# A change to a kernel

A Trainium2 kernel in raw Bass. Each change is traced through the code before it is run; then its result is given, and at the end why.

## The inputs

From the reference program:

~~~python
kernel_name = 'mk_conv_preact_d2_conv_nchw1024_r2_9e8e17'
~~~

The reference program's inputs, by name, type and shape:

~~~text
x: float32 [16, 512, 32, 32]
L0_conv_W: float32 [8, 64, 576]
L0_conv_b: float32 [8, 64]
L1_conv_conv1_w: float32 [128, 512]
L1_conv_conv1_b: float32 [128]
L1_conv_bn1_g: float32 [128]
L1_conv_bn1_b: float32 [128]
L1_conv_bn1_m: float32 [128]
L1_conv_bn1_v: float32 [128]
L1_conv_off_w: float32 [18, 128, 3, 3]
L1_conv_off_b: float32 [18]
L1_conv_dconv_w: float32 [128, 128, 3, 3]
L1_conv_dconv_b: float32 [128]
L1_conv_bn2_g: float32 [128]
L1_conv_bn2_b: float32 [128]
L1_conv_bn2_m: float32 [128]
L1_conv_bn2_v: float32 [128]
L1_conv_conv2_w: float32 [512, 128]
L1_conv_conv2_b: float32 [512]
L1_conv_bn3_g: float32 [512]
L1_conv_bn3_b: float32 [512]
L1_conv_bn3_m: float32 [512]
L1_conv_bn3_v: float32 [512]
~~~

## The kernel

This version passes the check below. Parts that the changes do not touch are left out, as marked.

~~~python
import concourse.bass as bass
from concourse import mybir
from contextlib import ExitStack
def build_program(nc, x, w_group, b_group, w_in, w_off, b_off, w_def, w_out, bn, eye, blocks, halves, offset_fold,
                  grid, tables, out):
    f32, f16, i32, u32 = mybir.dt.float32, mybir.dt.float16, mybir.dt.int32, mybir.dt.uint32
    ALU = mybir.AluOpType
    ACT = mybir.ActivationFunctionType
    IMAGES, CHANNELS, HEIGHT, WIDTH = 16, 512, 32, 32
    PIX = HEIGHT * WIDTH
    HALF = PIX // 2
    HROWS = HEIGHT // 2
    QUADS = CHANNELS // 128
    GROUPS = 8
    GIN = CHANNELS // GROUPS
    TAPS = 9
    PITCH = WIDTH + 2
    PLANE = PITCH * (HEIGHT + 2)
    TILES = 9
    ROWS = TILES * 128
    HPLANE = PITCH * (HEIGHT + 3)
    NDX = ROWS + PITCH
    CH = 128
    OFFS = 2 * TAPS
    CHUNKS = 2 * TAPS
    SLOTS = CHUNKS
    SHIFT = 7
    RING = 3
    TBUFS = 3
    PER = 4
    ROW = 4 * CH
    COLS = PIX // GIN
    XBUFS = 3
    CYCLE = 6
    EPS = 1e-5
    ctx = ExitStack()
    with ctx:
        def sb(name, shape, dt):
            return ctx.enter_context(nc.sbuf_tensor("sb_" + name, shape, dt))
        def sem(name):
            return ctx.enter_context(nc.semaphore(name))
        xc = sb("xc", [128, QUADS, PIX], f32)
        xl = sb("xl", [128, XBUFS, GROUPS, HALF], f32)
        split1 = sb("split1", [128, GROUPS, PLANE], f16)
        wg = sb("wg", [128, GROUPS, TAPS, 2 * GIN], f16)
        conv_sb = sb("conv_sb", [128, 2, PIX], f32)
        norm1 = sb("norm1", [128, PIX], f32)
        diff = sb("diff", [128, NDX + 2 * ROWS], f32)
        h_sb = sb("h_sb", [128, HPLANE], f32)
        h_split = sb("h_split", [128, 2, HPLANE], f16)
        table_sb = sb("table_sb", [128, TBUFS, ROW], f32)
        rows = sb("rows", [128, RING * PER, ROW], f32)
        val = sb("val", [128, 2, PER * CH], f32)
        valT = sb("valT", [128, 2, HALF], f32)
        w1 = sb("w1", [128, GROUPS * CH], f32)
        w1_norm = sb("w1_norm", [128, GROUPS * CH], f32)
        wo = sb("wo", [128, TAPS, 64], f16)
        wd = sb("wd", [128, TAPS * CH], f32)
        w2 = sb("w2", [128, QUADS * 128], f32)
        mid = sb("mid", [128, 2, HALF], f32)
        res = sb("res", [128, 2, HALF], f32)
        eye_sb = sb("eye_sb", [128, 128], f32)
        blocks_sb = sb("blocks_sb", [128, 128], f32)
        halves_sb = sb("halves_sb", [128, 128], f32)
        ofold_sb = sb("ofold_sb", [128, 2 * OFFS], f32)
        grid_sb = sb("grid_sb", [128, 8 * OFFS], f32)
        bias0 = sb("bias0", [128, QUADS], f32)
        bias_off = sb("bias_off", [128, 1], f32)
        eps_sb = sb("eps_sb", [128, 1], f32)
        warm = sb("warm", [128, 2], f32)
        bn_sb = sb("bn_sb", [128, 2 + GROUPS, 5], f32)
        bn_s = sb("bn_s", [128, 2 + GROUPS], f32)
        bn_t = sb("bn_t", [128, 2 + GROUPS], f32)
        bn_tmp = sb("bn_tmp", [128, 2 + GROUPS], f32)
        raw2 = sb("raw2", [128, 2, 6], f32)
        sums1 = sb("sums1", [128, 2, QUADS], f32)
        mv2 = sb("mv2", [128, GROUPS, 2], f32)
        gs1 = sb("gs1", [128, 6, QUADS], f32)
        gs2 = sb("gs2", [128, 6, GROUPS], f32)
        h_bias = sb("h_bias", [128, 1], f32)
        pos = sb("pos", [128, 8 * OFFS], f32)
        posi = sb("posi", [128, 8 * OFFS], i32)
        posf = sb("posf", [128, 8 * OFFS], f32)
        posg = sb("posg", [128, 8 * OFFS], f32)
        frac = sb("frac", [128, 2, 8, TAPS, 2], f32)
        ridx = sb("ridx", [128, 2, 8, TAPS], i32)
        dx, dy, dxy = diff[:, 0:NDX], diff[:, NDX:NDX + ROWS], diff[:, NDX + ROWS:NDX + 2 * ROWS]
        offs_sb = w1_norm[:, 0:HALF]
        raw_wg = rows[:, :, :].rearrange("p a b -> p (a b)")[:, 0:GROUPS * TAPS * GIN]
        raw_wo = diff[:, 0:TAPS * OFFS]
        banks = [ctx.enter_context(nc.psum_tensor(f"bank{n}", [128, 512], f32)) for n in range(8)]
        pair_ps = banks[0:2]
        shuf_ps = (banks[2], banks[5])
        small_ps = banks[3]
        stat1_ps = small_ps[:, 0:2 * QUADS]
        stat2_ps = small_ps[:, 2 * QUADS:2 * QUADS + 2 * GROUPS]
        shift_ps = small_ps[:, 32:33]
        offT_ps = small_ps[:, 64:64 + 8 * OFFS]
        valT_ps = banks[4]
        def_ps = banks[6]
        out_ps = banks[7]
        blocks_in = sem("blocks_in")
        wg_in = [sem(f"wg_in{q}") for q in range(QUADS)]
        wo_in = sem("wo_in")
        consts_in = sem("consts_in")
        pool_passed = sem("pool_passed")
        dve_passed = sem("dve_passed")
        pe_passed = sem("pe_passed")
        sp_passed = sem("sp_passed")
        zeroed = sem("zeroed")
        table_loaded = sem("table_loaded")
        w_high = sem("w_high")
        w_rounded = sem("w_rounded")
        w_low = sem("w_low")
        bn_chain = sem("bn_chain")
        bn_sqrt = sem("bn_sqrt")
        xc_loaded = [sem(f"xc_loaded{q}") for q in range(QUADS)]
        xl_loaded = [sem(f"xl_loaded{q}") for q in range(QUADS)]
        sums_done = sem("sums_done")
        mean1_done = sem("mean1_done")
        read1_done = sem("read1_done")
        chain1 = sem("chain1")
        var1_done = sem("var1_done")
        root1_done = sem("root1_done")
        scale1_done = sem("scale1_done")
        norm1_done = sem("norm1_done")
        low1_done = sem("low1_done")
        stats2_done = sem("stats2_done")
        agg2_chain = sem("agg2_chain")
        mean2_done = sem("mean2_done")
        read2_done = sem("read2_done")
        square2 = sem("square2")
        recip2 = sem("recip2")
        var2_done = sem("var2_done")
        root2_done = sem("root2_done")
        scale2_done = sem("scale2_done")
        w1_done = sem("w1_done")
        shift_done = sem("shift_done")
        bias_done = sem("bias_done")
        conv_done = sem("conv_done")
        conv_out = sem("conv_out")
        shuf_done = sem("shuf_done")
        mid_done = sem("mid_done")
        in_done = sem("in_done")
        h_done = sem("h_done")
        h_high = sem("h_high")
        h_low = sem("h_low")
        diff_done = sem("diff_done")
        tile_done = sem("tile_done")
        tile_out = sem("tile_out")
        tile_stored = [sem(f"tile_stored{n}") for n in range(TBUFS)]
        off_done = sem("off_done")
        off_out = sem("off_out")
        offT_done = sem("offT_done")
        pos_chain = sem("pos_chain")
        pos_done = sem("pos_done")
        gathered = [[sem(f"gathered{n}_{i}") for i in range(PER)] for n in range(RING)]
        lerp_y = sem("lerp_y")
        val_done = sem("val_done")
        valT_done = sem("valT_done")
        val_out = sem("val_out")
        def_done = sem("def_done")
        d_out = sem("d_out")
        out_done = sem("out_done")
        relu_done = sem("relu_done")
        sum_done = sem("sum_done")
        stored = [sem(f"stored{q}") for q in range(QUADS)]
        N_CONSTS = 11
        POOL_GROUPS = 4
        def count(per, image, n):
            total = image * per + n
            return max(total, 0) if isinstance(image, int) else total
        def landed(image, c):
            return count(16 * CHUNKS // RING, image, 16 * (c // RING + 1))
        def run(eng, step):
            for t in (-2, -1, 0, 1):
                step(t, t % CYCLE, t >= 1, t >= 0, t >= -1, True)
            with eng.Fori(0, (IMAGES - 4) // CYCLE) as j:
                for k in range(2, 2 + CYCLE):
                    step(CYCLE * j + k, k % CYCLE, True, True, True, True)
            step(IMAGES - 2, (IMAGES - 2) % CYCLE, True, True, True, False)
            step(IMAGES - 1, (IMAGES - 1) % CYCLE, True, True, False, False)
            step(IMAGES, IMAGES % CYCLE, True, False, False, False)
        CONV_FIRST = {3: 7, 4: 8, 5: 9, 6: 10, 7: 11, 8: 13, 9: 14, 12: 1, 13: 3}
        CONV_THEN = {2: 6, 7: 12, 9: 15, 11: 0, 12: 2, 16: 4, 17: 5}
        NEXT_CONV = 11
        BATCH_NORMS = 12
        WEIGHTS = {10: 1, 12: 2, 14: 3}
        SHUFFLE = {5: (1, 0), 6: (1, 1), 8: (2, 0), 9: (2, 1), 10: (3, 0), 11: (3, 1), 15: (0, 0), 16: (0, 1)}
        NEXT_SHUFFLE = 12
        FIRST_SHUFFLE = 15
        STATS = {2: 0, 7: 1, 10: 2, 12: 3}
        PARTS2 = (slice(0, 6), slice(6, 8))
        OUT_CONV = {9: 0, 10: 1, 11: 2, 12: 3, 13: 4, 14: 5, 15: 6, 16: 7}
        STORE = {11: 0, 13: 1, 15: 2, 17: 3}
        RELOAD = {12: 0, 14: 1, 16: 2}
        RELOAD_LAST = 4
        LOAD_X, LOAD_X_LATE = {14: 0, 17: 1}, {1: 2, 2: 3}
        MEAN2, VAR2, ROOT2, SCALE2 = (11, 13), (11, 13), (11, 13), (12, 14)
        W1 = {13: (0, 1, 2), 14: (3,)}
        IN_CONV = {14: (0, 1), 15: (2, 3)}
        SHIFT_SLOT = 15
        H_SLOT = 16
        OFFSET = {17: 0, 0: 1, 1: 2, 2: 3}
        TABLE = {0: (1, 3), 1: (1, 3), 2: (0, 1, 3), 3: (1, 3)}
        TRANSPOSE_OFFSETS, COORDINATES = 3, 4
        SUMS = {0: 0, 2: 1, 4: 2, 5: 3}
        MEAN1, VAR1, ROOT1, SCALE1 = 6, 7, 7, 8
        APPLY = {8: 0, 10: 1, 12: 2, 14: 3}
        def tile_at(s, place):
            if place not in TABLE.get(s, ()):
                return None
            return sum(len(TABLE[r]) for r in TABLE if r < s) + TABLE[s].index(place)
        def out_bank(g, last):
            return pair_ps[0] if last and g % 2 else out_ps
        def plane(ap, row, col, nrows):
            v = ap[:, row * PITCH:(row + nrows) * PITCH]
            return v.rearrange("p (r c) -> p r c", c=PITCH)[:, :, col:col + WIDTH]
        def chunk_at(s, lag, t, tail, b):
            v = s - SHIFT - lag
            if v >= 0:
                return (t, 0, v) if b else (None, 0, 0)
            return (t - 1, 1, v + CHUNKS) if tail and v + CHUNKS >= 0 else (None, 0, 0)
        block = ctx.enter_context(nc.Block())
        @block.sync
        def _(sp):
            def load_weights():
                sp.dma_start(blocks_sb[:, :], blocks).then_inc(blocks_in, 16)
                for q in range(QUADS):
                    cols = slice(2 * q * TAPS * GIN, (2 * q + 2) * TAPS * GIN)
                    for rows_of in (slice(0, 64), slice(64, 128)):
                        sp.dma_start(raw_wg[rows_of, cols], w_group[:, cols]).then_inc(wg_in[q], 16)
            def load_constants():
                sp.wait_ge(zeroed, 1)
                for dst, src in ((halves_sb[:, :], halves), (bias0[:, :], b_group), (bn_sb[:, :, :], bn),
                                 (w1[:, :], w_in), (bias_off[0:OFFS, :], b_off),
                                 (bias_off[64:64 + OFFS, :], b_off), (eye_sb[:, :], eye),
                                 (ofold_sb[:, :], offset_fold), (grid_sb[:, :], grid), (wd[:, :], w_def),
                                 (w2[:, :], w_out)):
                    sp.dma_start(dst, src).then_inc(consts_in, 16)
                sp.dma_start(raw_wo, w_off).then_inc(wo_in, 16)
            def step(t, u, tail, b, a2, a1):
                nxt, new = t + 1, t + 2
                def load_shuffled(image, buf, q):
                    for half in (0, 1):
                        src = x[bass.ds(image, 1), q, :, half * HALF:(half + 1) * HALF]
                        sp.dma_start(xl[64 * half:64 * half + 64, buf, 2 * q:2 * q + 2, :],
                                     src.rearrange("a (e c) n -> (a c) e n", e=2)).then_inc(xl_loaded[q], 16)
                def load_x(image, q):
                    sp.wait_ge(norm1_done, count(3 * QUADS, image, 3 * (q + 1 - QUADS)))
                    sp.dma_start(xc[:, q, :], x[bass.ds(image, 1), q].rearrange("a p n -> (a p) n"))\
                      .then_inc(xc_loaded[q], 16)
                if a1 and not a2:
                    for q in range(QUADS):
                        load_x(new, q)
                if a1 and not a2:
                    load_weights()
                    load_constants()
                    for q in range(QUADS - 1):
                        load_shuffled(new, (u + 2) % XBUFS, q)
                for s in range(SLOTS):
                    for m in [tile_at(s, place) for place in TABLE.get(s, ())] if b else ():
                        sp.wait_ge(tile_out, count(TILES, t, m + 1))
                        sp.dma_start(tables[u % 2][m * 128:(m + 1) * 128, :], table_sb[:, m % TBUFS, :])\
                          .then_inc(tile_stored[m % TBUFS], 16)
                    if a1 and new + 1 < IMAGES and s in LOAD_X:
                        load_x(new + 1, LOAD_X[s])
                    if a1 and a2 and s in LOAD_X_LATE:
                        load_x(new, LOAD_X_LATE[s])
                    if tail and s in STORE:
                        q = STORE[s]
                        sp.wait_ge(sum_done, count(GROUPS, t - 1, 2 * q + 2))
                        if q == 0:
                            sp.sem_inc(sp_passed, 1)
                        for half in (0, 1):
                            dst = out[bass.ds(t - 1, 1), q, :, half * HALF:(half + 1) * HALF]
                            sp.dma_start(dst.rearrange("a (e c) n -> (a c) e n", e=2),
                                         xl[64 * half:64 * half + 64, (u - 1) % XBUFS, 2 * q:2 * q + 2, :])\
                              .then_inc(stored[q], 16)
                    if a1 and a2 and s in RELOAD:
                        q = RELOAD[s]
                        if tail:
                            sp.wait_ge(stored[q], count(32, t - 1, 32))
                        else:
                            sp.wait_ge(mid_done, count(2 * QUADS, nxt, 2 * q + 2))
                        load_shuffled(new, (u + 2) % XBUFS, q)
                    if a2 and s == RELOAD_LAST:
                        q = QUADS - 1
                        if isinstance(t, int) and t < 2:
                            sp.wait_ge(mid_done, count(2 * QUADS, t, 2 * QUADS))
                        else:
                            sp.wait_ge(stored[q], count(32, t - 2, 32))
                        load_shuffled(nxt, (u + 1) % XBUFS, q)
# ... lines 294 to 298 left out
        def _(pool):
            def step(t, u, tail, b, a2, a1):
                if not b:
                    return
                pool.wait_ge(pos_done, count(1, t, 1))
                for n in range(TBUFS):
                    pool.wait_ge(tile_stored[n], count(16 * TILES // TBUFS, t, 16 * TILES // TBUFS))
                for c in range(CHUNKS):
                    half, k = divmod(c, TAPS)
                    pool.wait_ge(val_done, count(CHUNKS, t, c - RING + 1))
                    pool.sem_inc(pool_passed, 1)
                    for i in range(PER):
                        if i == 2:
                            pool.wait_ge(valT_done, count(CHUNKS, t, c - 2))
                            pool.sem_inc(pool_passed, 1)
                        pool.indirect_dma_start(
                            out=rows[:, (c % RING) * PER + i, :], out_offset=None, in_=tables[u % 2],
                            in_offset=bass.IndirectOffsetOnAxis(
                                ap=ridx[:, u % 2, half * PER + i, k:k + 1].bitcast(u32), axis=0),
                        ).then_inc(gathered[c % RING][i], 16)
            for g in range(POOL_GROUPS, GROUPS):
                pool.wait_ge(wg_in[g // 2], 2 * 16)
                nc.gpsimd.tensor_copy(wg[:, g, :, 0:GIN], raw_wg[:, g * TAPS * GIN:(g + 1) * TAPS * GIN]
# ... lines 322 to 324 left out
        def _(act):
            act.wait_ge(zeroed, 1)
            nc.scalar.activation(warm[:, 1:2], warm[:, 0:1], ACT.Sqrt).then_inc(table_loaded, 1)
            def batch_norms():
                act.wait_ge(consts_in, 16 * N_CONSTS)
                nc.scalar.activation(bn_tmp[:, :], bn_sb[:, :, 3], ACT.Sqrt, bias=eps_sb[:, 0:1]).then_inc(bn_sqrt, 1)
            def value_out(image, c):
                act.wait_ge(valT_done, count(CHUNKS, image, c + 1))
                act.wait_ge(def_done, count(CHUNKS, image, c - 1))
                nc.scalar.activation(valT[:, c % 2, :], valT_ps[:, :], ACT.Copy).then_inc(val_out, 1)
            def deform_out(image, half):
                act.wait_ge(def_done, count(CHUNKS, image, TAPS * (half + 1)))
                act.wait_ge(out_done, count(GROUPS, image, 0))
                nc.scalar.activation(mid[:, half, :], def_ps[:, :], ACT.Identity, bias=bn_t[:, 1:2],
                                     scale=bn_s[:, 1:2]).then_inc(d_out, 1)
            def relu_out(image, g, last):
                act.wait_ge(out_done, count(GROUPS, image, g + 1))
                act.wait_ge(sum_done, count(GROUPS, image, g - 1))
                nc.scalar.activation(res[:, g % 2, :], out_bank(g, last)[:, :], ACT.Relu, bias=bn_t[:, 2 + g:3 + g],
                                     scale=bn_s[:, 2 + g:3 + g]).then_inc(relu_done, 1)
            def conv_to_sbuf(image, n):
                q, half, part = n // 4, n // 2 % 2, n % 2
                if part == 0:
                    return
                act.wait_ge(conv_done, count(2 * QUADS, image, 2 * q + half + 1))
                act.wait_ge(shuf_done, count(2 * QUADS, image, 2 * q - 2))
                by_place = conv_sb[:, q % 2, :].rearrange("p (j h c) -> p c h j", h=2, j=COLS // 2)
                nc.scalar.activation(by_place[:, half * (GIN // 2):(half + 1) * (GIN // 2)],
                                     pair_ps[half][:, :].rearrange("p (c h j) -> p c h j", h=2, j=COLS // 2),
                                     ACT.Identity, bias=bias0[:, q:q + 1]).then_inc(conv_out, 1)
            def step(t, u, tail, b, a2, a1):
                nxt, new = t + 1, t + 2
                def sum1(q, n):
                    act.wait_ge(xc_loaded[q], count(16, new, 16))
                    if q == n == 0:
                        act.wait_ge(low1_done, count(2 * QUADS, new, 0))
                        act.wait_ge(mean1_done, count(1, new, 0))
                    act.wait_ge(sums_done, count(2 * QUADS, new, 2 * q + n))
                    nc.scalar.activation(norm1[:, :], xc[:, q, :], (ACT.Identity, ACT.Square)[n],
                                         accum_out=sums1[:, n, q:q + 1]).then_inc(sums_done, 1)
                def apply1(q):
                    act.wait_ge(scale1_done, count(1, new, 1))
                    act.wait_ge(low1_done, count(2 * QUADS, new, 2 * q))
                    nc.scalar.activation(norm1[:, :], xc[:, q, :], ACT.Identity, bias=gs1[:, 4, q:q + 1],
                                         scale=gs1[:, 3, q:q + 1]).then_inc(norm1_done, 1)
                def high1(q, e):
                    act.wait_ge(conv_done, count(2 * QUADS, nxt, 2 * q + 2))
                    p = slice(64 * e, 64 * e + 64)
                    nc.scalar.activation(
                        plane(split1[p, 2 * q + e, :], 1, 1, HEIGHT),
                        xc[p, q, :].rearrange("p (r c) -> p r c", c=WIDTH), ACT.Identity,
                        bias=gs1[p, 4, q:q + 1], scale=gs1[p, 3, q:q + 1]).then_inc(norm1_done, 1)
                def root2(part):
                    groups = PARTS2[part]
                    act.wait_ge(var2_done, count(2, nxt, part + 1))
                    nc.scalar.activation(gs2[:, 2, groups], gs2[:, 1, groups], ACT.Sqrt, bias=eps_sb[:, 0:1])\
                      .then_inc(root2_done, 1)
                def scale_w1(q):
                    act.wait_ge(scale2_done, count(2, nxt, 1 + q // 3))
                    act.wait_ge(in_done, count(2, nxt, 0))
                    act.wait_ge(offT_done, count(1, t, 1))
                    for g in (2 * q, 2 * q + 1):
                        w = slice(g * CH, (g + 1) * CH)
                        op = nc.scalar.activation(w1_norm[:, w], w1[:, w], ACT.Identity, scale=gs2[:, 3, g:g + 1])
                    op.then_inc(w1_done, 1)
                def h_out():
                    act.wait_ge(bias_done, count(1, nxt, 1))
                    act.wait_ge(tile_done, count(TILES, nxt, 0))
                    act.wait_ge(h_low, count(1, nxt, 0))
                    act.wait_ge(diff_done, count(3, nxt, 0))
                    for half in (0, 1):
                        act.wait_ge(in_done, count(2, nxt, half + 1))
                        nc.scalar.activation(
                            plane(h_sb[:, :], 1 + half * HROWS, 1, HROWS),
                            pair_ps[half][:, :].rearrange("p (r c) -> p r c", c=WIDTH), ACT.Relu,
                            bias=h_bias[:, 0:1], scale=bn_s[:, 0:1]).then_inc(h_done, 1)
                    act.wait_ge(h_done, count(2, nxt, 2))
                    act.wait_ge(off_done, count(1, nxt, 0))
                    nc.scalar.activation(h_split[:, 0, :], h_sb[:, :], ACT.Copy).then_inc(h_high, 1)
                def tile_to_sbuf(m):
                    act.wait_ge(tile_done, count(TILES, t, m + 1))
                    act.wait_ge(tile_stored[m % TBUFS], count(16 * TILES // TBUFS, t, 16 * (m // TBUFS)))
                    nc.scalar.activation(table_sb[:, m % TBUFS, :], shuf_ps[m % 2][:, :], ACT.Copy).then_inc(tile_out, 1)
                def offsets_out():
                    act.wait_ge(off_done, count(1, t, 1))
                    act.wait_ge(in_done, count(2, t, 2))
                    nc.scalar.activation(offs_sb[:, :], small_ps[:, :], ACT.Identity, bias=bias_off[:, 0:1])\
                      .then_inc(off_out, 1)
                for s in range(SLOTS):
                    if tail and s - 1 in OUT_CONV:
                        relu_out(t - 1, OUT_CONV[s - 1], not b)
                    if s == 0 and a2:
                        conv_to_sbuf(nxt, CONV_THEN[SLOTS - 1])
                    if s - 1 in CONV_THEN and (a1 if s > NEXT_CONV else a2):
                        conv_to_sbuf(new if s > NEXT_CONV else nxt, CONV_THEN[s - 1])
                    if a2 and s == H_SLOT:
                        h_out()
# ... lines 422 to 438 left out
                    if a1 and s in SUMS:
                        sum1(SUMS[s], 0)
                    if s in CONV_FIRST and (a1 if s >= NEXT_CONV else a2):
                        conv_to_sbuf(new if s >= NEXT_CONV else nxt, CONV_FIRST[s])
                    image, _, c = chunk_at(s, 1, t, tail, b)
                    if image is not None:
# ... lines 445 to 462 left out
        def _(dve):
# ... lines 464 to 485 left out
            def offset_weights():
                dve.wait_ge(wo_in, 16)
                nc.vector.tensor_copy(wo[:, :, 0:OFFS], raw_wo.rearrange("p (k o) -> p k o", o=OFFS))\
                  .then_inc(w_rounded, 1)
                dve.wait_ge(w_rounded, POOL_GROUPS // 2 + 1)
                nc.vector.tensor_tensor(wo[:, :, OFFS:2 * OFFS], raw_wo.rearrange("p (k o) -> p k o", o=OFFS),
                                        wo[:, :, 0:OFFS], ALU.subtract).then_inc(w_low, 1)
            def batch_norms():
                dve.wait_ge(bn_sqrt, 1)
                nc.vector.reciprocal(bn_t[:, :], bn_tmp[:, :]).then_inc(bn_chain, 1)
                dve.wait_ge(bn_chain, 1)
                nc.vector.tensor_tensor(bn_s[:, :], bn_t[:, :], bn_sb[:, :, 0], ALU.mult)
                nc.vector.tensor_tensor(bn_tmp[:, :], bn_sb[:, :, 4], bn_sb[:, :, 2], ALU.subtract)\
                  .then_inc(bn_chain, 1)
                dve.wait_ge(bn_chain, 2)
                nc.vector.tensor_tensor(bn_t[:, :], bn_tmp[:, :], bn_s[:, :], ALU.mult).then_inc(bn_chain, 1)
                dve.wait_ge(bn_chain, 3)
                nc.vector.tensor_tensor(bn_t[:, :], bn_t[:, :], bn_sb[:, :, 1], ALU.add).then_inc(bn_chain, 1)
            dve.wait_ge(zeroed, 2)
            weights(0)
            def step(t, u, tail, b, a2, a1):
                nxt, new = t + 1, t + 2
                def interpolate(image, parity, c):
                    half, k = divmod(c, TAPS)
                    first = (c % RING) * PER
                    for i in range(PER):
                        dve.wait_ge(gathered[c % RING][i], landed(image, c))
                        r = rows[:, first + i, :]
                        op = nc.vector.scalar_tensor_tensor(
                            r[:, 0:2 * CH], r[:, 2 * CH:4 * CH], frac[:, parity, half * PER + i, k, 0:1],
                            r[:, 0:2 * CH], ALU.mult, ALU.add)
                    op.then_inc(lerp_y, 1)
                    dve.wait_ge(valT_done, count(CHUNKS, image, c - 1))
                    dve.wait_ge(lerp_y, count(CHUNKS, image, c + 1))
                    for i in range(PER):
                        r = rows[:, first + i, :]
                        op = nc.vector.scalar_tensor_tensor(
                            val[:, c % 2, i * CH:(i + 1) * CH], r[:, CH:2 * CH],
                            frac[:, parity, half * PER + i, k, 1:2], r[:, 0:CH], ALU.mult, ALU.add)
                    op.then_inc(val_done, 1)
                def add_residual(image, buf, g):
                    dve.wait_ge(relu_done, count(GROUPS, image, g + 1))
                    nc.vector.tensor_tensor(xl[:, buf, g, :], res[:, g % 2, :], xl[:, buf, g, :], ALU.add)\
                      .then_inc(sum_done, 1)
                def variance1():
                    dve.wait_ge(mean1_done, count(1, new, 1))
                    nc.vector.tensor_scalar(gs1[:, 0:2, :].rearrange("p a b -> p (a b)"), stat1_ps, 1.0 / PIX, None,
                                            ALU.mult).then_inc(read1_done, 1)
                    dve.wait_ge(read1_done, count(1, new, 1))
                    nc.vector.tensor_tensor(gs1[:, 5, :], gs1[:, 0, :], gs1[:, 0, :], ALU.mult).then_inc(chain1, 1)
                    dve.wait_ge(chain1, count(2, new, 1))
                    nc.vector.tensor_tensor(gs1[:, 1, :], gs1[:, 1, :], gs1[:, 5, :], ALU.subtract)\
                      .then_inc(var1_done, 1)
                def scale1():
                    dve.wait_ge(root1_done, count(1, new, 1))
                    nc.vector.reciprocal(gs1[:, 3, :], gs1[:, 2, :]).then_inc(chain1, 1)
                    dve.wait_ge(chain1, count(2, new, 2))
                    nc.vector.scalar_tensor_tensor(gs1[:, 4, :], gs1[:, 0, :], -1.0, gs1[:, 3, :], ALU.mult,
                                                   ALU.mult).then_inc(scale1_done, 1)
                def low1(q):
                    for e in (0, 1):
                        p, o = slice(64 * e, 64 * e + 64), slice(64 - 64 * e, 128 - 64 * e)
                        dve.wait_ge(norm1_done, count(3 * QUADS, new, 3 * q + e + 2))
                        nc.vector.tensor_tensor(
                            plane(split1[o, 2 * q + e, :], 1, 1, HEIGHT),
                            norm1[p, :].rearrange("p (r c) -> p r c", c=WIDTH),
                            plane(split1[p, 2 * q + e, :], 1, 1, HEIGHT), ALU.subtract).then_inc(low1_done, 1)
                def add_shuffled(image, buf, q, part):
                    if part == 0:
                        dve.wait_ge(xl_loaded[q], count(32, image, 32))
                    dve.wait_ge(shuf_done, count(2 * QUADS, image, 2 * q + part + 1))
                    dst = xl[:, buf, 2 * q:2 * q + 2, part * (HALF // 2):(part + 1) * (HALF // 2)]
                    nc.vector.tensor_tensor(dst, shuf_ps[part].rearrange("p (e n) -> p e n", e=2), dst, ALU.add)\
                      .then_inc(mid_done, 1)
                def statistics2(q):
                    dve.wait_ge(mid_done, count(2 * QUADS, nxt, 2 * q + 2))
                    for e in (0, 1):
                        op = nc.vector.bn_stats(raw2[:, e, :], xl[:, (u + 1) % XBUFS, 2 * q + e, :])
                    op.then_inc(agg2_chain, 1)
                    dve.wait_ge(agg2_chain, count(2 * QUADS, nxt, 2 * q + 1))
                    dve.wait_ge(mean2_done, count(2, nxt, 0))
                    dve.sem_inc(dve_passed, 1)
                    for e in (0, 1):
                        op = nc.vector.bn_aggr(mv2[:, 2 * q + e, :], raw2[:, e:e + 1, :])
                    op.then_inc(agg2_chain, 1)
                    dve.wait_ge(agg2_chain, count(2 * QUADS, nxt, 2 * q + 2))
                    for g in (2 * q, 2 * q + 1):
                        op = nc.vector.scalar_tensor_tensor(mv2[:, g, 1:2], mv2[:, g, 0:1], mv2[:, g, 0:1],
                                                            mv2[:, g, 1:2], ALU.mult, ALU.add)
                    op.then_inc(stats2_done, 1)
                def variance2(part):
                    groups = PARTS2[part]
                    dve.wait_ge(mean2_done, count(2, nxt, part + 1))
                    nc.vector.tensor_copy(gs2[:, 0:2, groups],
                                          stat2_ps.rearrange("p (q m) -> p m q", m=2)[:, :, groups])\
                      .then_inc(read2_done, 1)
                    dve.wait_ge(read2_done, count(2, nxt, part + 1))
                    nc.vector.tensor_tensor(gs2[:, 5, groups], gs2[:, 0, groups], gs2[:, 0, groups], ALU.mult)\
                      .then_inc(square2, 1)
                    dve.wait_ge(square2, count(2, nxt, part + 1))
                    nc.vector.tensor_tensor(gs2[:, 1, groups], gs2[:, 1, groups], gs2[:, 5, groups], ALU.subtract)\
                      .then_inc(var2_done, 1)
                def scale2(part):
                    groups = PARTS2[part]
                    dve.wait_ge(root2_done, count(2, nxt, part + 1))
                    nc.vector.reciprocal(gs2[:, 3, groups], gs2[:, 2, groups]).then_inc(recip2, 1)
                    dve.wait_ge(recip2, count(2, nxt, part + 1))
                    nc.vector.scalar_tensor_tensor(gs2[:, 4, groups], gs2[:, 0, groups], -1.0, gs2[:, 3, groups],
                                                   ALU.mult, ALU.mult).then_inc(scale2_done, 1)
                def bias_of_h():
                    dve.wait_ge(shift_done, count(1, nxt, 1))
                    nc.vector.tensor_scalar(h_bias[:, :], shift_ps, bn_s[:, 0:1], bn_t[:, 0:1], ALU.mult, ALU.add)\
                      .then_inc(bias_done, 1)
                def differences():
                    dve.wait_ge(h_done, count(2, nxt, 2))
                    dve.wait_ge(tile_done, count(TILES, nxt, 0))
                    nc.vector.tensor_tensor(dx, h_sb[:, 1:NDX + 1], h_sb[:, 0:NDX], ALU.subtract)\
                      .then_inc(diff_done, 1)
                    nc.vector.tensor_tensor(dy, h_sb[:, PITCH:PITCH + ROWS], h_sb[:, 0:ROWS], ALU.subtract)\
                      .then_inc(diff_done, 1)
                    dve.wait_ge(diff_done, count(3, nxt, 1))
                    nc.vector.tensor_tensor(dxy, dx[:, PITCH:PITCH + ROWS], dx[:, 0:ROWS], ALU.subtract)\
                      .then_inc(diff_done, 1)
                    dve.wait_ge(h_high, count(1, nxt, 1))
                    nc.vector.tensor_tensor(h_split[:, 1, :], h_sb[:, :], h_split[:, 0, :], ALU.subtract)\
                      .then_inc(h_low, 1)
                def coordinates():
                    dve.wait_ge(offT_done, count(1, t, 1))
                    nc.vector.tensor_tensor(pos[:, :], offT_ps[:, :], grid_sb[:, :], ALU.add).then_inc(pos_chain, 1)
                    dve.wait_ge(pos_chain, count(8, t, 1))
                    nc.vector.tensor_scalar(pos[:, :], pos[:, :], -1.0, float(HEIGHT), ALU.max, ALU.min)\
                      .then_inc(pos_chain, 1)
                    dve.wait_ge(pos_chain, count(8, t, 2))
                    nc.vector.tensor_copy(posi[:, :], pos[:, :]).then_inc(pos_chain, 1)
                    dve.wait_ge(pos_chain, count(8, t, 3))
                    nc.vector.tensor_copy(posf[:, :], posi[:, :]).then_inc(pos_chain, 1)
                    dve.wait_ge(pos_chain, count(8, t, 4))
                    nc.vector.tensor_tensor(posg[:, :], posf[:, :], pos[:, :], ALU.is_gt).then_inc(pos_chain, 1)
                    dve.wait_ge(pos_chain, count(8, t, 5))
                    nc.vector.tensor_tensor(posf[:, :], posf[:, :], posg[:, :], ALU.subtract).then_inc(pos_chain, 1)
                    dve.wait_ge(pos_chain, count(8, t, 6))
                    nc.vector.tensor_scalar(posf[:, :], posf[:, :], float(HEIGHT - 1), None, ALU.min)\
                      .then_inc(pos_chain, 1)
                    dve.wait_ge(pos_chain, count(8, t, 7))
                    yx = posf[:, :].rearrange("p (a b c) -> p a b c", b=TAPS, c=2)
                    row = posg[:, 0:8 * TAPS].rearrange("p (a b) -> p a b", b=TAPS)
                    nc.vector.scalar_tensor_tensor(row, yx[:, :, :, 0], float(PITCH), yx[:, :, :, 1], ALU.mult,
                                                   ALU.add).then_inc(pos_chain, 1)
                    dve.wait_ge(pos_chain, count(8, t, 8))
                    nc.vector.tensor_scalar(ridx[:, u % 2, :, :], row, float(PITCH + 1), None, ALU.add)
                    nc.vector.tensor_tensor(frac[:, u % 2, :, :, :].rearrange("p a b c -> p (a b c)"), pos[:, :],
                                            posf[:, :], ALU.subtract).then_inc(pos_done, 1)
                for s in range(SLOTS):
                    if a1 and s == VAR1:
                        variance1()
                    if a1 and s == SCALE1:
                        scale1()
                    if a2 and s == SHIFT_SLOT + 1:
                        bias_of_h()
                    if s - 1 in SHUFFLE and (a1 if s > NEXT_SHUFFLE else a2):
                        if s > NEXT_SHUFFLE:
                            add_shuffled(new, (u + 2) % XBUFS, *SHUFFLE[s - 1])
                        else:
                            add_shuffled(nxt, (u + 1) % XBUFS, *SHUFFLE[s - 1])
                    image, back, c = chunk_at(s, 0, t, tail, b)
                    if image is not None:
# ... lines 652 to 671 left out
            run(dve, step)
        @block.tensor
        def _(pe):
            pe.wait_ge(blocks_in, 16)
            def transpose_values(image, c):
                pe.wait_ge(val_done, count(CHUNKS, image, c + 1))
                pe.wait_ge(val_out, count(CHUNKS, image, c))
                for i in range(PER):
                    op = nc.tensor.transpose(valT_ps[:, i * CH:(i + 1) * CH],
                                             val[:, c % 2, i * CH:(i + 1) * CH], eye_sb[:, :])
                op.then_inc(valT_done, 1)
            def deform(image, c):
                half, k = divmod(c, TAPS)
                pe.wait_ge(val_out, count(CHUNKS, image, c + 1))
                if k == 0:
                    pe.wait_ge(d_out, count(2, image, half))
                nc.tensor.matmul(def_ps[:, :], wd[:, k * CH:(k + 1) * CH], valT[:, c % 2, :], start=k == 0,
                                 stop=k == TAPS - 1).then_inc(def_done, 1)
            def out_conv(image, g, last):
                if g == 0:
                    pe.wait_ge(d_out, count(2, image, 2))
                if last and g == 1:
                    pe.wait_ge(h_done, count(2, image, 2))
                pe.wait_ge(relu_done, count(GROUPS, image, g - last))
                for half in (0, 1):
                    op = nc.tensor.matmul(out_bank(g, last)[64 * half:64 * half + 64, :], w2[:, g * GIN:(g + 1) * GIN],
                                          mid[:, half, :], start=True, stop=True)
                op.then_inc(out_done, 1)
            def group_conv(image, n):
# ... lines 701 to 707 left out
                for k in range(TAPS):
                    ky, kx = divmod(k, 3)
                    for e in (0, 1):
                        op = nc.tensor.matmul(pair_ps[half][64 * e:64 * e + 64, :],
                                              wg[:, 2 * q + e, k, part * GIN:(part + 1) * GIN],
                                              plane(split1[:, 2 * q + e, :], ky + half * HROWS, kx, HROWS),
# ... lines 714 to 716 left out
            def shuffle(image, q, part):
                pe.wait_ge(conv_out, count(2 * QUADS, image, 2 * q + 2))
                pe.wait_ge(mid_done, count(2 * QUADS, image, 2 * q + part - 1))
                if q == 1 and part == 0:
                    pe.wait_ge(tile_out, count(TILES, image - 1, TILES))
                dst = shuf_ps[part].rearrange("p (e j o) -> p j e o", e=2, o=GIN)
                for jj in range(COLS // 4):
                    j = part * (COLS // 4) + jj
                    op = nc.tensor.transpose(dst[:, jj], conv_sb[:, q % 2, j * 128:(j + 1) * 128], eye_sb[:, :])
                op.then_inc(shuf_done, 1)
            def offset_conv(image, quarter, third):
                part = quarter // 2
                if quarter == third == 0:
                    pe.wait_ge(w_low, QUADS + 1)
                    pe.wait_ge(bias_done, count(1, image, 1))
                    pe.wait_ge(h_high, count(1, image, 1))
                if quarter == 2 and third == 0:
                    pe.wait_ge(h_low, count(1, image, 1))
                for k in (range(5), range(5, TAPS))[quarter % 2][2 * third:2 * third + 2]:
                    ky, kx = divmod(k, 3)
                    for half in (0, 1):
                        op = nc.tensor.matmul(small_ps[64 * half:64 * half + 64, :], wo[:, k, :],
                                              plane(h_split[:, part, :], ky + half * HROWS, kx, HROWS),
                                              start=part == k == 0, stop=part == 1 and k == TAPS - 1)
                    if part == 1 and k == TAPS - 1:
                        op.then_inc(off_done, 1)
            def step(t, u, tail, b, a2, a1):
                nxt, new = t + 1, t + 2
                def mean1():
                    pe.wait_ge(sums_done, count(2 * QUADS, new, 2 * QUADS))
                    pe.wait_ge(pos_done, count(1, t, 1))
                    nc.tensor.matmul(stat1_ps, blocks_sb[:, :], sums1[:, :, :].rearrange("p a b -> p (a b)"),
                                     start=True, stop=True).then_inc(mean1_done, 1)
                def mean2(part):
                    groups = PARTS2[part]
                    pe.wait_ge(stats2_done, count(QUADS, nxt, groups.stop // 2))
                    if part == 1:
                        pe.wait_ge(read2_done, count(2, nxt, 1))
                    elif a1:
                        pe.wait_ge(read1_done, count(1, new, 1))
                    else:
                        pe.wait_ge(pos_done, count(1, t, 1))
                    nc.tensor.matmul(stat2_ps[:, 2 * groups.start:2 * groups.stop], halves_sb[:, :],
                                     mv2[:, groups, :].rearrange("p a b -> p (a b)"), start=True, stop=True)\
                      .then_inc(mean2_done, 1)
                def in_conv(q):
                    pe.wait_ge(w1_done, count(QUADS, nxt, q + 1))
                    for g in (2 * q, 2 * q + 1):
                        for half in (0, 1):
                            if g == 0 and a1:
                                pe.wait_ge(conv_out, count(2 * QUADS, new, 1 + half))
                            elif g == 0:
                                pe.wait_ge(conv_out, count(2 * QUADS, nxt, 2 * QUADS - 1 + half))
                            p = slice(64 * half, 64 * half + 64)
                            op = nc.tensor.matmul(pair_ps[half][:, :], w1_norm[p, g * CH:(g + 1) * CH],
                                                  xl[p, (u + 1) % XBUFS, g, :], start=g == 0, stop=g == GROUPS - 1)
                            if g == GROUPS - 1:
                                op.then_inc(in_done, 1)
                def shift_product():
                    pe.wait_ge(scale2_done, count(2, nxt, 2))
                    for g in range(GROUPS):
                        op = nc.tensor.matmul(shift_ps, w1[0:64, g * CH:(g + 1) * CH], gs2[0:64, 4, g:g + 1],
                                              start=g == 0, stop=g == GROUPS - 1)
                    op.then_inc(shift_done, 1)
                def table_tile(m):
                    if m < 2:
                        pe.wait_ge(mid_done, count(2 * QUADS, nxt, m + 1) if a2 else count(2 * QUADS, t, 2 * QUADS))
                        pe.wait_ge(diff_done, count(3, t, 3))
                    else:
                        pe.wait_ge(tile_out, count(TILES, t, m - 1))
                    r = slice(m * 128, (m + 1) * 128)
                    for i, src in enumerate((h_sb[:, r], dx[:, r], dy[:, r], dxy[:, r])):
                        op = nc.tensor.transpose(shuf_ps[m % 2][:, i * CH:(i + 1) * CH], src, eye_sb[:, :])
                    op.then_inc(tile_done, 1)
                def transpose_offsets():
                    pe.wait_ge(off_out, count(1, t, 1))
                    by_block = offT_ps.rearrange("p (h i c) -> p i h c", h=2, i=PER)
                    for i in range(PER):
                        op = nc.tensor.matmul(by_block[:, i], offs_sb[:, i * 128:(i + 1) * 128], ofold_sb[:, :],
                                              start=True, stop=True)
                    op.then_inc(offT_done, 1)
                def offsets_and_table(s, place):
                    image = nxt if s == SLOTS - 1 else t
                    if s in OFFSET and (a2 if s == SLOTS - 1 else b) and place < 3:
                        offset_conv(image, OFFSET[s], place)
                    if b and tile_at(s, place) is not None:
                        table_tile(tile_at(s, place))
                for s in range(SLOTS):
                    conv_of = (new if s >= NEXT_CONV else nxt) if (a1 if s >= NEXT_CONV else a2) else None
                    if s < SLOTS - 1:
                        offsets_and_table(s, 0)
                    if conv_of is not None and s in CONV_FIRST:
                        group_conv(conv_of, CONV_FIRST[s])
                    image, _, c = chunk_at(s, 1, t, tail, b)
                    if image is not None:
                        transpose_values(image, c)
                    if a2 and s in MEAN2:
                        mean2(MEAN2.index(s))
                    if a1 and s == MEAN1:
                        mean1()
                    if a1 and not a2 and s == FIRST_SHUFFLE:
                        pe.wait_ge(consts_in, 16 * N_CONSTS)
                    if a2 and s == SHIFT_SLOT:
                        shift_product()
                    if s < SLOTS - 1:
                        offsets_and_table(s, 1)
                    for q in IN_CONV.get(s, ()) if a2 else ():
                        in_conv(q)
                    if s in SHUFFLE and (a1 if s >= NEXT_SHUFFLE else a2):
                        shuffle(new if s >= NEXT_SHUFFLE else nxt, *SHUFFLE[s])
                    if conv_of is not None and s in CONV_THEN:
                        group_conv(conv_of, CONV_THEN[s])
                    if s == SLOTS - 1:
                        offsets_and_table(s, 0)
                        offsets_and_table(s, 1)
                    offsets_and_table(s, 2)
# ... lines 833 to 859 left out
def kernel(x, L0_conv_W, L0_conv_b, L1_conv_conv1_w, L1_conv_conv1_b, L1_conv_bn1_g, L1_conv_bn1_b, L1_conv_bn1_m,
# ... lines 861 to 866 left out
    def wide(*vectors):
        return np.stack([np.asarray(v).reshape(-1, 128).T for v in vectors], axis=-1)
    def both(*vectors):
        return np.stack([np.tile(np.asarray(v).reshape(-1, 64).T, (2, 1)) for v in vectors], axis=-1)
# ... lines 871 to 874 left out
        both(L1_conv_bn3_g, L1_conv_bn3_b, L1_conv_bn3_m, L1_conv_bn3_v, L1_conv_conv2_b)], axis=1)
    arrays = {
# ... lines 877 to 879 left out
        "w_in": np.tile(np.asarray(L1_conv_conv1_w).T.reshape(8, 64, 128).transpose(1, 0, 2).reshape(64, -1), (2, 1)),
# ... lines 881 to 888 left out
    args = [nc.dram_tensor(name, a.shape, mybir.dt.from_np(a.dtype), kind="ExternalInput").ap()
            for name, a in arrays.items()]
    tables = [nc.dram_tensor(f"table{n}", (9 * 128, 512), mybir.dt.float32, kind="Internal").ap() for n in (0, 1)]
    out = nc.dram_tensor("out", (16, 4, 128, 1024), mybir.dt.float32, kind="ExternalOutput").ap()
# ... lines 893 to 896 left out
~~~

## The check

Each version is built for the chip and then run in the instruction-level simulator with its race detector on. The run must end, and the outputs must be finite and agree with the reference within bounds. A version can fail by a data race, a semaphore race, a deadlock, NaN or inf, wrong values, a read of memory that it has not written, or a refusal by the build. The simulator fills memory that was never written with NaN and refuses most reads of bytes that still belong to an earlier tile.

## Change 1, to the kernel above

~~~diff
--- before.py
+++ after.py
@@ -77,7 +77,7 @@
         mv2 = sb("mv2", [128, GROUPS, 2], f32)
         gs1 = sb("gs1", [128, 6, QUADS], f32)
         gs2 = sb("gs2", [128, 6, GROUPS], f32)
-        h_bias = sb("h_bias", [128, 1], f32)
+        h_bias = sb("h_bias", [128, 2], f32)
         pos = sb("pos", [128, 8 * OFFS], f32)
         posi = sb("posi", [128, 8 * OFFS], i32)
         posf = sb("posf", [128, 8 * OFFS], f32)
@@ -94,7 +94,7 @@
         small_ps = banks[3]
         stat1_ps = small_ps[:, 0:2 * QUADS]
         stat2_ps = small_ps[:, 2 * QUADS:2 * QUADS + 2 * GROUPS]
-        shift_ps = small_ps[:, 32:33]
+        shift_ps = small_ps[:, 32:34]
         offT_ps = small_ps[:, 64:64 + 8 * OFFS]
         valT_ps = banks[4]
         def_ps = banks[6]
@@ -136,6 +136,7 @@
         scale2_done = sem("scale2_done")
         w1_done = sem("w1_done")
         shift_done = sem("shift_done")
+        bias_half = sem("bias_half")
         bias_done = sem("bias_done")
         conv_done = sem("conv_done")
         conv_out = sem("conv_out")
@@ -181,9 +182,9 @@
             step(IMAGES - 2, (IMAGES - 2) % CYCLE, True, True, True, False)
             step(IMAGES - 1, (IMAGES - 1) % CYCLE, True, True, False, False)
             step(IMAGES, IMAGES % CYCLE, True, False, False, False)
-        CONV_FIRST = {3: 7, 4: 8, 5: 9, 6: 10, 7: 11, 8: 13, 9: 14, 12: 1, 13: 3}
-        CONV_THEN = {2: 6, 7: 12, 9: 15, 11: 0, 12: 2, 16: 4, 17: 5}
-        NEXT_CONV = 11
+        CONV_FIRST = {3: 7, 4: 8, 5: 9, 6: 10, 7: 11, 8: 13, 9: 14, 10: 0, 12: 1, 13: 3}
+        CONV_THEN = {2: 6, 7: 12, 9: 15, 12: 2, 16: 4, 17: 5}
+        NEXT_CONV = 10
         BATCH_NORMS = 12
         WEIGHTS = {10: 1, 12: 2, 14: 3}
         SHUFFLE = {5: (1, 0), 6: (1, 1), 8: (2, 0), 9: (2, 1), 10: (3, 0), 11: (3, 1), 15: (0, 0), 16: (0, 1)}
@@ -202,7 +203,7 @@
         SHIFT_SLOT = 15
         H_SLOT = 16
         OFFSET = {17: 0, 0: 1, 1: 2, 2: 3}
-        TABLE = {0: (1, 3), 1: (1, 3), 2: (0, 1, 3), 3: (1, 3)}
+        TABLE = {0: (1, 3), 1: (0, 1, 3), 2: (0, 1, 3), 3: (0,)}
         TRANSPOSE_OFFSETS, COORDINATES = 3, 4
         SUMS = {0: 0, 2: 1, 4: 2, 5: 3}
         MEAN1, VAR1, ROOT1, SCALE1 = 6, 7, 7, 8
@@ -594,8 +595,11 @@
                                                    ALU.mult, ALU.mult).then_inc(scale2_done, 1)
                 def bias_of_h():
                     dve.wait_ge(shift_done, count(1, nxt, 1))
-                    nc.vector.tensor_scalar(h_bias[:, :], shift_ps, bn_s[:, 0:1], bn_t[:, 0:1], ALU.mult, ALU.add)\
-                      .then_inc(bias_done, 1)
+                    nc.vector.tensor_scalar(h_bias[:, 1:2], shift_ps[:, 1:2], bn_s[:, 0:1], bn_t[:, 0:1], ALU.mult,
+                                            ALU.add).then_inc(bias_half, 1)
+                    dve.wait_ge(bias_half, count(1, nxt, 1))
+                    nc.vector.scalar_tensor_tensor(h_bias[:, 0:1], shift_ps[:, 0:1], bn_s[:, 0:1], h_bias[:, 1:2],
+                                                   ALU.mult, ALU.add).then_inc(bias_done, 1)
                 def differences():
                     dve.wait_ge(h_done, count(2, nxt, 2))
                     dve.wait_ge(tile_done, count(TILES, nxt, 0))
@@ -775,8 +779,9 @@
                 def shift_product():
                     pe.wait_ge(scale2_done, count(2, nxt, 2))
                     for g in range(GROUPS):
-                        op = nc.tensor.matmul(shift_ps, w1[0:64, g * CH:(g + 1) * CH], gs2[0:64, 4, g:g + 1],
-                                              start=g == 0, stop=g == GROUPS - 1)
+                        p = slice(64 * (g % 2), 64 * (g % 2) + 64)
+                        op = nc.tensor.matmul(shift_ps[:, g % 2:g % 2 + 1], w1[p, g * CH:(g + 1) * CH],
+                                              gs2[p, 4, g:g + 1], start=g < 2, stop=g >= GROUPS - 2)
                     op.then_inc(shift_done, 1)
                 def table_tile(m):
                     if m < 2:
~~~

### Trace

1. The hunks, in order.
 - `h_bias` goes from [128, 1] to [128, 2].
 - `shift_ps` goes from column 32 to columns 32:34 of bank 3.
 - A new semaphore `bias_half` is added.
 - Conv n=0 moves from `CONV_THEN[11]` to `CONV_FIRST[10]`, and `NEXT_CONV` goes from 11 to 10. This touches `pair_ps[0]`, `split1`, `conv_done` and `conv_out`.
 - `TABLE` moves tiles between places. This touches banks 2 and 5, `table_sb`, `tile_done` and `tile_out`.
 - `bias_of_h` becomes two VectorE instructions.
 - `shift_product` splits even and odd g over partitions 0-63 and 64-127 and over two PSUM columns.

2. Space and overlap. `h_bias` grows by 4 bytes per partition, which is negligible. In bank 3 the other users are `stat1_ps` at columns 0:8, `stat2_ps` at 8:24 and `offT_ps` from 64. Column 33 collides with none of them by bytes.

3. Conv move, which image. PE uses `conv_of = (new if s >= NEXT_CONV else nxt)`.
 - Slot 9 holds n=14 and n=15 and stays on nxt.
 - Slot 10 held no conv before and now runs n=0 for new, under a1.
 - On ACT, `s - 1 in CONV_THEN` with `s > NEXT_CONV` gives s=8 (n=12) nxt, s=10 (n=15) nxt because 10 > 10 is false, s=13 (n=2) new, s=17 (n=4) new, and s=0 (n=5) nxt.
 - For n=0, `part == 0` returns at once. n=1 at slot 12 still copies the result.
 The images match on both engines.

4. Conv move, ordering. Does n=0 find its inputs and its bank? `APPLY` has q=0 at slot 8, so ACT issues the norm1 work there, after SCALE1 at VectorE slot 8. `pair_ps[0]` was last read by the copy for n=13 at ACT slot 8. The waits at the head of `group_conv`, and the slot of `low1`, are in left-out lines, so neither can be quoted. For chunks, VectorE at slot 10 interpolates c=3 and waits for `valT_done` count 2, meaning chunks 0 and 1, which PE transposes at slots 8 and 9. VectorE can therefore get through slot 10 while PE stands at its head. No cycle appears in the printed lines. `in_conv` at slot 14 still waits for `conv_out` counts 1 and 2 of new, produced at slots 12 and 13.

5. TABLE. The counts are 2+3+3+1 = 9 = TILES, as before.
 - Slot 0 holds tiles 0, 1; slot 1 holds 2, 3, 4; slot 2 holds 5, 6, 7; slot 3 holds 8.
 - Tile 2, at slot 1 place 0, waits for `tile_out` ≥ 1, which is tile 0's copy. The bank is `shuf_ps[0]`, which tile 0 used.
 - Tile 5 at slot 2 place 0 waits for `tile_out` ≥ 4, which is tile 3's copy. That is the same bank 5.
 - Tile 8 waits for `tile_out` ≥ 7, which is tile 6.
 - SP walks `TABLE.get(s, ())` in the same order, so ring slot m % 3 stays in step.
 - Shuffle (1, 0) at slot 5 still waits for all 9 copies.
 The ACT call sites of `tile_to_sbuf` are left out. Place 0 was already used in slot 2, so it is a known place name. Nothing printed fails here.

6. `bias_of_h`. The first instruction writes `h_bias[:, 1:2]` and increments `bias_half`. The wait `count(1, nxt, 1)` is 1 for image 0 and 16 for image 15, one increment per image. The read of `h_bias[:, 1:2]` is thus ordered. Each instruction has one PSUM tensor input. The final increment on `bias_done` follows both reads, so `offset_conv`, which overwrites all of bank 3, stays behind both. ACT reads only column 0, whose write keeps its old place in the chain. Closed by `dve.wait_ge(bias_half, count(1, nxt, 1))`.

7. `shift_product`, operands. Does `w1[64:128]` hold the same weights? The host builds `w_in` with `np.tile(..., (2, 1))`, so the second 64 rows repeat the first. `gs2[64:128, 4, :]` is written by `scale2` over all 128 partitions. Reading `gs2[p, 4, g:g+1]` at p = 64..127 is therefore defined. Whether its values equal those of the lower half depends on the content of `halves`, which is left out; `scale_w1` applies `gs2` per partition to both halves of the same tiled weights, consistent with equal halves.

8. `shift_product`, the flags by hand. Bank 3, all four quadrants, M=128.
 - g=0: column 32, start True. The bank's written-bits are cleared, P0 is written, and bit 32 is set.
 - g=1: column 33, `start=g < 2` is True. The Trainium skill's PSUM page says a `first_mm` matmul clears the bits of the whole 2 KiB bank on the quadrants it writes, not just of its output columns. Bit 32 is cleared while data P0 remains. P1 is written and bit 33 is set.
 - g=2: column 32, start False. Bit 32 is clear, so P2 overwrites P0 and the bit is set.
 - g=3: column 33, bit set, giving P1+P3.
 - g=4: column 32 = P2+P4. g=5: column 33 = P1+P3+P5.
 - g=6 and g=7, stop True: column 32 = P2+P4+P6, column 33 = P1+P3+P5+P7.
 P0 is lost for every image. The old code had one start in the group, at g=0, and kept all eight terms.

9. Does the loss matter? `h_bias` should be bn_s·(P0+…+P7)+bn_t and now lacks bn_s·P0. P0 is the product of the first group's 64 weight rows with −mean·rstd. The main product in `in_conv` still carries group 0 unshifted, so h is off by a constant per channel. That constant passes through Relu into the offsets, the table and the output. With a per-channel mean of a few hundredths, the error is around a percent of h. If group 0's means were almost zero it could hide within the bounds, since the bounds and inputs are not printed. All values stay finite, because P2 is an ordinary value.

10. A second matter in the same loop. g=0 uses array rows 0-63 and g=1 uses rows 64-127, both writing bank 3 with no wait between. The TensorE material in the Trainium skill's PSUM page says writes from different row tiles into one bank at the same time are a collision, with silently wrong sums at 1-2 columns. `in_conv` avoids this by sending each row half to its own bank. A checker that models row tiles could report this as a bank conflict. Both writes are on one queue and touch different bytes, and the overlap depends on timing, so this is possible rather than certain.

11. Weighing. The conv and table moves and the VectorE chain show no fault in printed lines. The second start in bank 3 drops group 0's term on every schedule. The row-tile overlap is the rival, a bank conflict that may or may not be seen. The forecast is finite but wrong values.

Verdict before the run: it gives wrong values (chance of passing: 7 in 100).

### Result

The version failed with a data race.

~~~text
PsumBankConflict: PSUM bank conflict (core 0): PE WRITE(bank3) and the earlier PE WRITE(bank3) both use PSUM bank 3, partitions 0-31, and nothing orders them: the earlier instruction is PE instruction #405 and engine PE is only synchronized with PE instructions through #396. PSUM collision: two Tensor Engine matmuls from different row tiles (stationary operands at SBUF partitions 0 and 64, tiling mode 64x128) write the same PSUM bank quadrant (partitions 0-127 and 0-127) without ordering. The PE array runs different row tiles of one tiling mode concurrently; on trn2 this is NRT error 1004 (PSUM_COLLISION) at 4 or more fp32 columns per matmul and silently wrong sums at 1-2 columns.
Prior Instruction I-12404 :  PE Matmult wait:S[scale2_done]>=2 out=[dt.float32@bank3_set+32:[[512, 128], [1, 1]]] in=[dt.float32@sb_gs2_set+32:[[48, 64], [1, 1]], dt.float32@sb_w1_set:[[1024, 64], [1, 128]]] start_tensor_calc=True stop_tensor_calc=False tile_size=(64, 128) tile_position=(0, 0) 
Current Instruction I-12405 :  PE Matmult out=[dt.float32@bank3_set+33:[[512, 128], [1, 1]]] in=[dt.float32@sb_gs2_set+3105:[[48, 64], [1, 1]], dt.float32@sb_w1_set+65664:[[1024, 64], [1, 128]]] start_tensor_calc=True stop_tensor_calc=False tile_size=(64, 128) tile_position=(64, 0) 
~~~

## Trying a fix

Step 10 found this: instructions #405 and I-12405 are the g=0 and g=1 matmuls, row tiles 0 and 64, in bank3. No free bank is evident, so a semaphore must separate complete even and odd sums; consecutive groups also cure step 8's lost term.

~~~diff
--- before.py
+++ after.py
@@ -137,4 +137,5 @@
         w1_done = sem("w1_done")
         shift_done = sem("shift_done")
+        shift_half = sem("shift_half")
         bias_half = sem("bias_half")
         bias_done = sem("bias_done")
@@ -779,9 +780,12 @@
                 def shift_product():
                     pe.wait_ge(scale2_done, count(2, nxt, 2))
-                    for g in range(GROUPS):
-                        p = slice(64 * (g % 2), 64 * (g % 2) + 64)
-                        op = nc.tensor.matmul(shift_ps[:, g % 2:g % 2 + 1], w1[p, g * CH:(g + 1) * CH],
-                                              gs2[p, 4, g:g + 1], start=g < 2, stop=g >= GROUPS - 2)
-                    op.then_inc(shift_done, 1)
+                    for odd, finished in ((0, shift_half), (1, shift_done)):
+                        p = slice(64 * odd, 64 * odd + 64)
+                        if odd:
+                            pe.wait_ge(shift_half, count(1, nxt, 1))
+                        for g in range(odd, GROUPS, 2):
+                            op = nc.tensor.matmul(shift_ps[:, odd:odd + 1], w1[p, g * CH:(g + 1) * CH],
+                                                  gs2[p, 4, g:g + 1], start=g < 2, stop=g >= GROUPS - 2)
+                        op.then_inc(finished, 1)
                 def table_tile(m):
                     if m < 2:
~~~

The wait on `shift_half` follows the increment on g=6, so every row-0 write ends before g=1 starts. That start clears bits but leaves column 32's finished sum, which receives no further matmul. One increment per image matches `count(1, nxt, 1)`, and the wait cannot block since its producer precedes it. The main risk is a hidden fault in the moved conv or table tiles, whose waits and copy sites are partly left out. Chance of passing: 79 in 100.

The patched version passed the check.

The patched version passed. The wait on `shift_half` cures the fault: the even sum is complete before row tile 64 writes bank 3, and the regrouping leaves no even term after the second start. It gives up the overlap of even and odd matmuls, but keeps the two columns, both row halves and the conv and table moves. The pass does not test each hunk alone, and the patched version was not run on a chip.

## Why change 1 failed

The rule stands in the message and in the Trainium skill's PSUM page: different row tiles of one tiling mode may not write one quadrant of a PSUM bank at the same time, disjoint columns included, and software must order them. Before the change every matmul of the loop read `w1[0:64, ...]`, so all eight used one row tile and queue order was enough.

A chip would be harmed: the page reports silently wrong sums at 1-2 fp32 columns, and each of these matmuls writes one.

The trace in hindsight. Step 10 found the exact pair but called it "possible rather than certain", and step 11 ranked it below the wrong sum. It was assumed that the detector needs a real overlap in time. It asks only whether something orders the accesses, and the loop held no wait. The race is met at the first `shift_product`, before any output is compared. Step 10's remark that both writes are on one queue was no protection between row tiles.

Step 8's second fault follows from the PSUM page but was not run to an output. The patched version keeps `start=g < 2`, yet no even matmul comes after g=1, so the cleared bit of column 32 meets no later write of that sum. Step 9's size estimate was a guess. Step 2's list of the other users of bank 3 is incomplete: `offset_conv` writes all of `small_ps`, as step 6 says, and `offsets_out` reads it.

Step 7 left open whether the upper half of `gs2` equals the lower. The patched version still reads it for odd g, and its outputs agree within bounds. The conv and table moves of steps 3 to 5 also stand in the patched version.

To carry over. When a change splits a matmul's contraction over different row tiles of one tiling mode, such as partitions 0-63 and 64-127, check that the tiles write no common quadrant of a PSUM bank, which for outputs over all 128 partitions means different banks, or that a wait or an explicit drain orders them; disjoint columns and a shared TensorE queue do not order them. In a ranking, an unordered pair in a race-detected run precedes a wrong sum seen only in the output.
